# A change to a kernel

A Trainium2 kernel in Tile for eight cores. Each change is traced through the code before it is run; then its result is given, and at the end why.

## The inputs

From the reference program:

~~~python
kernel_name = 'mk_seq_preln_d2_jaxref_r8_ad51bc'
~~~

The reference program's inputs, by name, type and shape, before any split over the cores:

~~~text
L0_attn_x: bfloat16 [2, 1024, 128]
L0_attn_ln_gamma: bfloat16 [128]
L0_attn_ln_beta: bfloat16 [128]
L0_attn_w_qkv: bfloat16 [128, 3072]
L0_attn_w_out: bfloat16 [1024, 128]
L0_ffn_switch_w: bfloat16 [128, 8]
L0_ffn_switch_b: bfloat16 [8]
L0_ffn_w1: bfloat16 [8, 128, 512]
L0_ffn_b1: bfloat16 [8, 512]
L0_ffn_w2: bfloat16 [8, 512, 128]
L0_ffn_b2: bfloat16 [8, 128]
L1_attn_Wq: bfloat16 [128, 128]
L1_attn_bq: bfloat16 [128]
L1_attn_Wk: bfloat16 [128, 128]
L1_attn_bk: bfloat16 [128]
L1_attn_Wv: bfloat16 [128, 128]
L1_attn_bv: bfloat16 [128]
L1_attn_Wo: bfloat16 [128, 128]
L1_attn_bo: bfloat16 [128]
L1_ffn_W_r: bfloat16 [128, 128]
L1_ffn_W_k: bfloat16 [128, 128]
L1_ffn_W_v: bfloat16 [128, 128]
L1_ffn_mu_r: bfloat16 [128]
L1_ffn_mu_k: bfloat16 [128]
~~~

## The kernel

This version passes the check below. Parts that the changes do not touch are left out, as marked.

~~~python
import numpy as np
import ml_dtypes
from concourse import mybir, bass
from concourse.libnrt import get_dma_mask_from_physical, logical_to_physical_core_id
ACT = mybir.ActivationFunctionType
ALU = mybir.AluOpType
BF = mybir.dt.bfloat16
F32 = mybir.dt.float32
AX = mybir.AxisListType
POOL = mybir.EngineType.Pool
GROUPS = [list(range(8))]
HALVES = [[0, 1, 2, 3], [4, 5, 6, 7]]
EPS = 1e-5
def input_shard_spec():
    return {"L0_attn_x": ("core_a", None, None)}
def _bf(a):
    return np.ascontiguousarray(a, dtype=np.float32).astype(ml_dtypes.bfloat16)
def _rope_tables():
    inv = 1.0 / 10000.0 ** (np.arange(0, 64, 2, dtype=np.float32) / 64.0)
    pos = np.maximum(np.arange(1024, dtype=np.float32) - 1.0, 0.0)
    ang = inv[:, None] * pos[None, :]
    c, s = np.cos(ang), np.sin(ang)
# ... lines 23 to 56 left out
CHUNKS = [(0, 4), (4, 2), (6, 2)]
def kernel(tc, ins, outs):
    nc = tc.nc
    out = outs[0]
    V, S, G, T = nc.vector, nc.scalar, nc.gpsimd, nc.tensor
    x = ins["L0_attn_x"]
    NCH = len(CHUNKS)
# ... lines 64 to 67 left out
    sb = tc.alloc_tile_pool(name="sb", bufs=1)
    wk = tc.alloc_tile_pool(name="wk", bufs=3)
    psS = tc.alloc_tile_pool(name="psS", bufs=2, space=bass.MemoryType.PSUM)
    psV = tc.alloc_tile_pool(name="psV", bufs=1, space=bass.MemoryType.PSUM)
    psM = tc.alloc_tile_pool(name="psM", bufs=2, space=bass.MemoryType.PSUM)
    def mk(shape, dt, name):
        return sb.tile(shape, dt, name=name)
    def misc(shape, dt=F32):
        return psM.tile(shape, dt, tag="m", name="m")
    sched = tc.manual_schedule(
        engines={mybir.EngineType.PE, mybir.EngineType.Activation, mybir.EngineType.DVE}
# ... lines 79 to 87 left out
    W = mk([128, 3, 256], BF, "W")
# ... lines 89 to 106 left out
    for c, (m0, nm) in enumerate(CHUNKS):
# ... lines 108 to 114 left out
    WO = mk([128, 8, 128], BF, "WO")
# ... lines 116 to 121 left out
    W1 = mk([128, 8, 512], BF, "W1")
    nc.sync.dma_start(out=W1[:], in_=ins["L0_ffn_w1"].rearrange("e c f -> c e f"))
    B1 = mk([8, 512], BF, "B1")
# ... lines 125 to 142 left out
    def heat(n):
        d = psS.tile([128, 2, 512], F32, name="s")
        for _ in range(n):
            T.matmul(d[:, 0, :], warm[:, 0:128], warm[:], start=True, stop=True)
# ... lines 147 to 149 left out
    VT = mk([128, 8, 4, 65], BF, "VT")
    G.memset(VT[:, :, :, 64:65], 1.0)
    VX = mk([128, 8, 4, 128], BF, "VX")
# ... lines 153 to 177 left out
    def ln0_scale(h):
        for m in range(4 * h, 4 * h + 4):
            xz = xzs[m] = mk([128, 128], BF, f"xz{m}")
            V.tensor_scalar(xz[:], xa[:, m, :], mv[:, m, 0:1], rs[:, m:m + 1], ALU.subtract, ALU.mult)
# ... lines 182 to 191 left out
                S.activation(xnT[:, o], pf, ACT.Identity, bias=gbf[:, 1:2], scale=gbf[:, 0:1])
    QT = [mk([128, 1024], BF, f"QT{p}") for p in range(2)]
    KT = [mk([128, 1024], BF, f"KT{p}") for p in range(2)]
    def qk_proj(s, p, h, dst, early=True):
        o = slice(512 * h, 512 * h + 512)
        wa = W[:, s, 128 * p:128 * p + 128]
        wb = Wsw[:, s, 2 * p:2 * p + 2, :, :].rearrange("p h u c -> p (h u c)")
        t1 = wk.tile([128, 2, 512], BF, name="t1")
        a = psS.tile([128, 2, 512], F32, name="s")
        T.matmul(a[:, 0, :], wa, xnT[:, o], start=True, stop=True)
        T.matmul(a[:, 1, :], wb, xnT[:, o], start=True, stop=True)
        t0 = wk.tile([128, 2, 512], BF, name="t0")
        for i in range(2):
            S.copy(t0[:, i, :], a[:, i, :])
            V.tensor_mul(t1[:, i, :], t0[:, i, :], rope[:, i, o])
        V.tensor_add(dst[:, o], t1[:, 0, :], t1[:, 1, :])
    def qk_late(s, p, h, dst):
        o = slice(512 * h, 512 * h + 512)
        wa = W[:, s, 128 * p:128 * p + 128]
        wb = Wsw[:, s, 2 * p:2 * p + 2, :, :].rearrange("p h u c -> p (h u c)")
        t1 = wk.tile([128, 2, 512], BF, name="t1")
        for i, w in enumerate((wa, wb)):
            a = misc([128, 512])
            T.matmul(a[:], w, xnT[:, o], start=True, stop=True)
            V.tensor_mul(t1[:, i, :], a[:], rope[:, i, o])
            if i == 1:
                (V if (s, p, h) == (1, 0, 1) else G).tensor_add(dst[:, o], t1[:, 0, :], t1[:, 1, :])
            yield
    def v_proj(t2_, act=False):
        a = misc([128, 2, 256])
        for i in range(2):
            t = 2 * t2_ + i
            T.matmul(a[:, i, :], xnT[:, 128 * t:128 * t + 128], W[:, 2, :], start=True, stop=True)
        o = VT[:, 2 * t2_:2 * t2_ + 2, :, 0:64]
        i_ = a[:].rearrange("p t (h c) -> p t h c", h=4)
        if act:
            S.copy(o, i_)
        else:
            V.tensor_copy(o, i_)
# ... lines 231 to 233 left out
    ln0_scale(0)
    ln0_out(0)
    ln0_scale(1)
    qk_proj(0, 0, 0, QT[0], early=True)
    qk_proj(1, 0, 0, KT[0], early=True)
    ln0_out(1)
    v_proj(0, act=True)
    def rest_proj():
        yield from qk_late(1, 0, 1, KT[0])
        v_proj(1)
        yield
        v_proj(2)
        yield
        v_proj(3)
        yield
        for args in ((0, 1, 0, QT[1]), (1, 1, 0, KT[1]), (1, 1, 1, KT[1]), (0, 0, 1, QT[0]), (0, 1, 1, QT[1])):
            for _ in qk_late(*args):
                yield
                yield
    WT = mk([128, 7, 128], BF, "WT")
    colf = mk([128, 5], F32, "colf")
    swf = mk([128, 8], F32, "swf")
# ... lines 256 to 260 left out
    def consts():
        V.tensor_copy(ccf[:], ccst[:, 256:259])
        V.tensor_copy(amf[:], amask)
        V.tensor_copy(swf[:], sw[:])
        G.memset(onef[:], 1.0)
        V.tensor_copy(rowf[:], rows[:])
        for e in range(8):
            G.memset(iota[:, e:e + 1], float(e))
        yield
        for g0, g1 in ((0, 4), (4, 7)):
            pw = misc([128, 4, 128], BF)
            for i in range(g0, g1):
                T.transpose(pw[:, i - g0, :], Wraw[:, i, :], ident)
            V.tensor_copy(WT[:, g0:g1, :], pw[:, 0:g1 - g0, :])
            yield
        V.tensor_copy(colf[:], cols[:])
        yield
    def group_send(srcs, dst, dst_of):
        with tc.collective(replica_groups=GROUPS, shared_outs=[dst], sems=1, alternate_barrier_sems=True) as cc:
            (r,) = cc.sems
            for arm in tc.SwitchCoreId([POOL], n=128):
                me = arm.logical % 8
                base = arm.logical - me
                g0 = me - me % 4
                phys = [logical_to_physical_core_id(base + g0 + k, node_id_4=arm.node_id_4) for k in range(4)]
                masks = _masks4(arm.pa.phys, phys)
                cc.remote_dma_fused([
                    bass.RemoteDMATransfer(
                        srcs=[bass.Src(srcs(k))],
                        dsts=[bass.Dst(dst_of(me % 4, k), rid=arm.pa.rid, pnc=phys[k] % 8, write_sem=r.sem)],
                        dma_engine_mask=masks[k],
                    )
                    for k in range(4)
                ])
            cc.wait_inc(r, 16, acquire=[dst])
    def layer_norm(xt, n, o):
        s6 = wk.tile([128, 6], F32, name="s6")
        m2 = wk.tile([128, 2], F32, name="m2")
        r1 = wk.tile([128, 1], F32, name="r1")
        ve = wk.tile([128, 1], F32, name="ve")
        V.bn_stats(s6[0:n, :], xt)
        V.bn_aggr(m2[0:n, :], s6[0:n, :])
        V.tensor_scalar(ve[0:n, :], m2[0:n, 1:2], EPS, None, ALU.add)
        G.tensor_tensor(r1[0:n, :], ve[0:n, :], mhalf[0:n, 0:1], ALU.pow)
        V.tensor_scalar(o, xt, m2[0:n, 0:1], r1[0:n, 0:1], ALU.subtract, ALU.mult)
    def ln_steps(xt, n, o, extra=None):
        s6 = wk.tile([128, 6], F32, name="s6")
        m2 = wk.tile([128, 2], F32, name="m2")
        r1 = wk.tile([128, 1], F32, name="r1")
        ve = wk.tile([128, 1], F32, name="ve")
        V.bn_stats(s6[0:n, :], xt)
        V.bn_aggr(m2[0:n, :], s6[0:n, :])
        V.tensor_scalar(ve[0:n, :], m2[0:n, 1:2], EPS, None, ALU.add)
        G.tensor_tensor(r1[0:n, :], ve[0:n, :], mhalf[0:n, 0:1], ALU.pow)
        if extra:
            extra()
        yield
        V.tensor_scalar(o, xt, m2[0:n, 0:1], r1[0:n, 0:1], ALU.subtract, ALU.mult)
        yield
    RC = [[mk([128, 128 * nm], BF, f"R{c}{p}") for p in range(2)] for c, (m0, nm) in enumerate(CHUNKS)]
    def pipeline(work, scores, values, ready):
        i, q = 0, []
        while i < len(work) or q:
            if i < len(work) and ready(work[i]):
                q.append((work[i], scores(*work[i])))
                i += 1
                yield
                if len(q) < 3 and i < len(work) and ready(work[i]):
                    continue
            if q:
                w, pt = q.pop(0)
                values(*w, pt)
            yield
    def attn_all():
        pvs = {}
        def scores(c, p, u):
            m0, nm = CHUNKS[c]
            nq = 128 * nm
            per = 4 // nm
            s = psS.tile([128, 2, 512], F32, name="s")
            for i in range(per):
                t = per * u + i
                for a in range(2):
                    T.matmul(
                        s[:, a, nq * i:nq * i + nq], KT[p][64 * a:64 * a + 64, 128 * t:128 * t + 128],
                        QT[p][64 * a:64 * a + 64, 128 * m0:128 * m0 + nq],
                        start=True, stop=True, tile_position=(64 * a, 0), skip_group_check=True,
                    )
            pt = wk.tile([128, 2, per, nq], BF, name="pt")
            S.activation(pt[:].rearrange("p a i q -> p a (i q)"), s[:, :, 0:per * nq], ACT.Exp, scale=0.125)
            return pt
        def values(c, p, u, pt):
            m0, nm = CHUNKS[c]
            per = 4 // nm
            if u == 0:
                pvs[c, p] = [psV.tile([128, 4, 65], F32, name=f"pv{a}") for a in range(2)]
# ... lines 357 to 367 left out
            cx = wk.tile([128, 4, 2, 64], BF, name="cx")
            for a in range(2):
                rc = wk.tile([128, 4], F32, name="rc")
# ... lines 371 to 374 left out
            cf = cx[:].rearrange("p m a c -> p (m a c)")
            R = RC[c][p]
            group_send(lambda k: cf[32 * k:32 * k + 32, 0:128 * nm], R[:], lambda me, k: R[32 * me:32 * me + 32, :])
        work = [(c, p, u) for c in range(NCH) for p in range(2) for u in range(2 * CHUNKS[c][1])]
        yield from pipeline(work, scores, values, lambda w: True)
    x2 = [mk([32 * nm, 128], F32, f"x2{c}") for c, (m0, nm) in enumerate(CHUNKS)]
    pay = [mk([128, 34 * nm], BF, f"pay{c}") for c, (m0, nm) in enumerate(CHUNKS)]
    HT = [mk([128, 4, 34 * nm], BF, f"HT{c}") for c, (m0, nm) in enumerate(CHUNKS)]
    halo_src = mk([128, 2, 9], BF, "halo_src")
    G.memset(halo_src[:, :, 0:1], 0.0)
    def tail(c, idle):
        m0, nm = CHUNKS[c]
        n = 32 * nm
        def evac(o, i, alt):
            if idle and alt:
                S.copy(o, i)
            else:
                V.tensor_copy(o, i)
        cts = []
        for p in range(2):
            pt = misc([128, 4, 128], BF)
            for m in range(nm):
                T.transpose(pt[:, m, :], RC[c][p][:, 128 * m:128 * m + 128], ident)
            ct = wk.tile([128, 4, 4, 32], BF, name="ct")
            V.tensor_copy(
                ct[:, :, 0:nm, :].rearrange("p h m r -> p m h r"),
                pt[:, 0:nm, :].rearrange("p m (h r) -> p m h r", h=4),
            )
            cts.append(ct)
            yield
        po = misc([128, 128])
        for p in range(2):
            for hg in range(4):
                T.matmul(
                    po[0:n, :], cts[p][:, hg, 0:nm, :].rearrange("p m r -> p (m r)"), WO[:, 2 * hg + p, :],
                    start=(hg + p == 0), stop=(hg + p == 4), skip_group_check=True,
                )
        x1 = wk.tile([128, 128], F32, name="x1")[0:n, :]
        V.tensor_add(x1, po[0:n, :], xo[c][:])
        yield
        tt = wk.tile([128, 128], F32, name="tt")[0:n, :]
        yield from ln_steps(x1, n, tt)
        tb = wk.tile([128, 128], BF, name="tb")[0:n, :]
        V.tensor_copy(tb, tt)
        ptf = misc([128, 128])
        T.transpose(ptf[:, 0:n], tt, idf[0:n, 0:n])
        tTf = wk.tile([128, 128], F32, name="tTf")
        V.tensor_copy(tTf[:, 0:n], ptf[:, 0:n])
        yield
        pl = misc([128, 8])
        T.matmul(pl[0:n, :], tTf[:, 0:n], swf[:], start=True, stop=False)
        T.matmul(pl[0:n, :], onef[:, 0:n], rowf[:, 0:8], start=False, stop=True)
        lg = wk.tile([128, 8], F32, name="lg")[0:n, :]
        V.tensor_copy(lg, pl[0:n, :])
        mx = wk.tile([128, 8], F32, name="mx")[0:n, :]
        ix = wk.tile([128, 8], mybir.dt.uint32, name="ix")[0:n, :]
        V.max_with_indices(mx, ix, lg)
        ixf = wk.tile([128, 1], F32, name="ixf")[0:n, :]
        V.tensor_copy(ixf, ix[:, 0:1])
        mask = wk.tile([128, 8], BF, name="mask")[0:n, :]
        V.tensor_scalar(mask, iota[0:n, :], ixf, None, ALU.is_equal)
        yield
        dm = wk.tile([128, 8, 128], BF, name="dm")
        te = wk.tile([128, 8, 128], BF, name="te")
        for h in range(2):
            e0 = slice(4 * h, 4 * h + 4)
            V.tensor_mul(
                dm[0:n, e0, 0:n], ident[0:n, 0:n].unsqueeze(1).to_broadcast([n, 4, n]),
                mask[:, e0].unsqueeze(2).to_broadcast([n, 4, n]),
            )
        nm_ = wk.tile([128, 1], F32, name="nm")[0:n, :]
        V.tensor_scalar(nm_, mx[:, 0:1], -1.0, None, ALU.mult)
        yield
        pes = []
        for h in range(2):
            e0 = slice(4 * h, 4 * h + 4)
            pe = misc([128, 4, 128])
            T.matmul(pe[:, :, 0:n], tb, dm[0:n, e0, 0:n], start=True, stop=True)
            evac(te[:, e0, 0:n], pe[:, :, 0:n], h == 0)
            yield
        ex = wk.tile([128, 8], F32, name="ex")[0:n, :]
        den = wk.tile([128, 1], F32, name="den")[0:n, :]
        S.activation(ex, lg, ACT.Exp, bias=nm_, accum_out=den)
        pm = misc([8, 128], BF)
        T.transpose(pm[:, 0:n], mask, ident[0:n, 0:n])
        mT = wk.tile([8, 128], BF, name="mT")[:, 0:n]
        V.tensor_copy(mT, pm[:, 0:n])
        gate = wk.tile([128, 1], F32, name="gate")[0:n, :]
        V.reciprocal(gate, den)
        gm = wk.tile([128, 8], F32, name="gm")[0:n, :]
        V.tensor_scalar(gm, mask, gate, 0.5, ALU.mult, ALU.mult)
        yield
        gl = wk.tile([128, 4, 128], BF, name="gl")
        xhs, ths = [], []
        for h in range(2):
            ph = misc([128, 2, 128])
            for f2 in range(2):
                f = 2 * h + f2
                for e in range(8):
                    T.matmul(
                        ph[:, f2, 0:n], W1[:, e, 128 * f:128 * f + 128], te[:, e, 0:n], start=(e == 0), stop=False
                    )
                T.matmul(ph[:, f2, 0:n], B1[:, 128 * f:128 * f + 128], mT, start=False, stop=True)
                if f2 == 0:
                    yield
            xh = wk.tile([128, 2, 128], BF, name="xh")[:, :, 0:n]
            evac(xh, ph[:, :, 0:n], True)
            sq = wk.tile([128, 2, 128], BF, name="sq")[:, :, 0:n]
            V.tensor_mul(sq, xh, xh)
            V.tensor_scalar(sq, sq, 0.044715, 1.0, ALU.mult, ALU.add)
            V.tensor_mul(sq, sq, xh)
            yield
            th = wk.tile([128, 2, 128], BF, name="th")[:, :, 0:n]
            S.activation(th, sq, ACT.Tanh, scale=0.7978845608028654)
            xhs.append(xh)
            ths.append(th)
        pb = misc([128, 128])
        T.matmul(pb[0:n, :], mT, B2[:], start=True, stop=True)
        xc = x2[c][:]
        V.scalar_tensor_tensor(xc, pb[0:n, :], gate, x1, ALU.mult, ALU.add)
        for h in range(2):
            V.scalar_tensor_tensor(gl[:, 2 * h:2 * h + 2, 0:n], ths[h], 1.0, xhs[h], ALU.add, ALU.mult)
        yield
        for h in range(2):
            py = misc([128, 4, 128])
            for f in range(4):
                T.matmul(
                    py[0:n].rearrange("p e d -> p (e d)"), gl[:, f, 0:n], W2[:, 4 * h:4 * h + 4, f, :],
                    start=(f == 0), stop=(f == 3),
                )
            for e in range(4):
                V.scalar_tensor_tensor(xc, py[0:n, e, :], gm[:, 4 * h + e:4 * h + e + 1], xc, ALU.mult, ALU.add)
            yield
        x2b = wk.tile([128, 128], BF, name="x2b")[0:n, :]
        h2 = wk.tile([128, 128], BF, name="h2")[0:n, :]
        yield from ln_steps(xc, n, h2, lambda: V.tensor_copy(x2b, xc))
        pt = misc([128, 2, 128], BF)
        T.transpose(pt[:, 1, 0:n], x2b, ident[0:n, 0:n])
        T.transpose(pt[:, 0, 0:n], h2, ident[0:n, 0:n])
        pc = pay[c]
        evac(pc[:, 0:n], pt[:, 0, 0:n], True)
        hl = halo_src[:, :, m0 + 1:m0 + nm + 1]
        V.tensor_copy(hl, pt[:, :, 0:n].rearrange("p u (m r) -> p u m r", r=32)[:, :, :, 31])
        hs = wk.tile([128, 2, 4], F32, name="hs")[:, :, 0:nm]
        V.tensor_scalar(hs, halo_src[:, :, m0:m0 + nm], ccf[:, 0:1], None, ALU.mult)
        V.scalar_tensor_tensor(
            pc[:, n:n + 2 * nm].rearrange("p (u m) -> p u m", u=2), hl, ccf[:, 1:2], hs, ALU.mult, ALU.add
        )
        H = HT[c]
        group_send(lambda k: pc[:], H[:], lambda me, k: H[:, (me - k) % 4, :])
        yield
    Q4 = [mk([128, 4, 33 * nm], BF, f"Q4{c}") for c, (m0, nm) in enumerate(CHUNKS)]
    K1 = mk([128, 8, 128], BF, "K1")
    KA = mk([128, 8, 128], BF, "KA")
    KB = mk([128, 8, 128], BF, "KB")
    VM = mk([128, 8, 128], BF, "VM")
    VXv = VX[:].rearrange("p t a (g b d) -> p t a g b d", g=4, b=4)
    done = set()
    def prep(c, idle):
        m0, nm = CHUNKS[c]
        n = 32 * nm
        H = HT[c]
# ... lines 537 to 543 left out
            V.tensor_scalar(ko[:, 2:4], ki[:, 2:4], colf[:, 1:2], None, ALU.add)
        else:
            V.tensor_scalar(ko, ki, colf[:, 1:2], None, ALU.add)
        yield
        pq = misc([128, 4, 33])
        T.matmul(pq[:, 0:nm, 1:33], WT[:, 0, :], H[:, 0, 0:n], start=True, stop=True, skip_group_check=True)
        T.matmul(pq[:, 0:nm, 0], WT[:, 0, :], H[:, 3, n:n + nm], start=True, stop=True, skip_group_check=True)
        for a in range(4):
            V.tensor_scalar(
                Q4[c][:, a, :], pq[:, 0:nm, :].rearrange("p m r -> p (m r)"), colf[:, 0:1], amf[:, a:a + 1],
                ALU.add, ALU.mult,
            )
        yield
        V.tensor_mul(KA[:, ms, :], K1[:, ms, :], ccst[:, 0:128].unsqueeze(1).to_broadcast([128, nm, 128]))
        (V if idle else G).tensor_mul(
            KB[:, ms, :], K1[:, ms, :], ccst[:, 128:256].unsqueeze(1).to_broadcast([128, nm, 128])
        )
        yield
        pvv = misc([128, 4, 128])
        for m in range(nm):
            for s in range(4):
# ... lines 565 to 573 left out
        for a in range(4):
            V.tensor_copy(VXv[:, ms, a, :, a, :], Vv[:, :, :, a, :])
        done.add(c)
        yield
    nd = []
    started = set()
    def pv_mm(o, bank, quads, lhs, rhs, tp):
        st_ = any((bank, q) not in started for q in quads)
        started.update((bank, q) for q in quads)
        T.matmul(o, lhs, rhs, start=st_, stop=False, tile_position=tp, skip_group_check=True)
    left = {}
    def wait_window(c):
        while left.get(c, 1):
            yield
    def window_all():
        def chunks_of(c):
            m0, nm = CHUNKS[c]
            items = [(t, m) for t in range(m0 + nm) for m in range(max(t, m0), m0 + nm)]
            return [items[i:i + 3] for i in range(0, len(items), 3)]
# ... lines 593 to 601 left out
        def scores(c, ch, gp):
            m0, nm = CHUNKS[c]
            s = psS.tile([128, 2, 512], F32, name="s")
            sv = s[:, :, 0:396].rearrange("p g (a c) -> p g a c", a=4)
            for t, m, k, off in runs_of(ch):
                parts = [(K1, 33 * (m - m0), 33 * off, 33 * k)]
                if m == t:
                    q0 = 33 * (m - m0)
                    parts = [(KA, q0 + 1, 33 * off + 1, 32), (KB, q0, 33 * off, 1)]
                    if k > 1:
                        parts.append((K1, q0 + 33, 33 * off + 33, 33 * (k - 1)))
                for lhs, q0, o0, w in parts:
                    for gi in range(2):
                        g = 2 * gp + gi
                        T.matmul(
                            sv[:, gi, :, o0:o0 + w], lhs[32 * g:32 * g + 32, t, :],
                            Q4[c][32 * g:32 * g + 32, :, q0:q0 + w],
                            start=True, stop=True, tile_position=(32 * g, 0), skip_group_check=True,
                        )
            w = 33 * len(ch)
            pt = wk.tile([128, 2, 4, 99], BF, name="pt1")
            S.activation(pt[:, :, :, 0:w], sv[:, :, :, 0:w], ACT.Exp, scale=float(8.0 ** -0.5))
            return pt
        def values(c, ch, gp, pt):
            if not nd:
                nd.extend(psV.tile([128, 264], F32, name=f"pv{a}") for a in range(2))
# ... lines 628 to 643 left out
            left[c] -= 1
        work = [(c, ch, gp) for c in range(NCH) for ch in chunks_of(c) for gp in range(2)]
        left.update({c: sum(w[0] == c for w in work) for c in range(NCH)})
        yield from pipeline(work, scores, values, lambda w: w[0] in done)
    def masked(c):
        num, dnm = nd
        m0, nm = CHUNKS[c]
        for t in range(m0 + 1, 8):
            hi = min(t, m0 + nm)
            o = slice(33 * m0, 33 * hi)
            rhs = cst[:, 260:260 + 33 * (hi - m0)]
            pv_mm(num[:, o], 0, range(4), VM[:, t, :], rhs, None)
            pv_mm(dnm[:, o], 1, range(4), ones, rhs, None)
        yield
    bob = rows[:, 8:136]
    qd = [nc.sync, nc.scalar]
    def finish(c):
        yield from wait_window(c)
        num, dnm = nd
        m0, nm = CHUNKS[c]
        n, w = 32 * nm, 33 * nm
        o = slice(33 * m0, 33 * m0 + w)
        rd = wk.tile([128, 132], F32, name="rd")[:, 0:w]
        V.reciprocal(rd[0:64], dnm[64:128, o])
        V.reciprocal(rd[64:128], dnm[0:64, o])
        V.tensor_mul(rd, num[:, o], rd)
        rv = rd.rearrange("p (m r) -> p m r", r=33)
        c8 = wk.tile([128, 4], BF, name="c8")[:, 0:nm]
        V.tensor_scalar(c8, rv[:, :, 0], colf[:, 2:3], None, ALU.add)
        cT = wk.tile([128, 128], BF, name="cT")[:, 0:n]
        V.tensor_scalar(cT.rearrange("p (m r) -> p m r", r=32), rv[:, :, 1:33], colf[:, 2:3], None, ALU.add)
        h3T = wk.tile([128, 4, 33], BF, name="h3T")[:, 0:nm, :]
        yield
        p8 = misc([4, 128])[0:nm, :]
        T.matmul(p8, c8, WT[:, 3, :], start=True, stop=False)
        T.matmul(p8, HT[c][:, 3, n + nm:n + 2 * nm], ident, start=False, stop=False)
        T.matmul(p8, ones[0:1, 0:nm], bob, start=False, stop=True)
        px = misc([128, 128])[0:n, :]
        T.matmul(px, cT, WT[:, 3, :], start=True, stop=False)
        T.matmul(px, ones[0:1, 0:n], bob, start=False, stop=True)
        x8 = wk.tile([4, 128], F32, name="x8")[0:nm, :]
        V.tensor_copy(x8, p8)
        x3 = wk.tile([128, 128], F32, name="x3")[0:n, :]
        V.tensor_add(x3, px, x2[c][:])
        h3 = wk.tile([128, 128], BF, name="h3")[0:n, :]
        layer_norm(x3, n, h3)
        h8 = wk.tile([4, 128], BF, name="h8")[0:nm, :]
        layer_norm(x8, nm, h8)
        yield
        pt = misc([128, 128], BF)[:, 0:n]
        T.transpose(pt, h3, ident[0:n, 0:n])
        V.tensor_copy(h3T[:, :, 1:33], pt.rearrange("p (m r) -> p m r", r=32))
# ... lines 696 to 699 left out
            V.tensor_copy(h3T[:, 1:nm, 0], p8t[:, 1:nm])
        else:
            V.tensor_copy(h3T[:, :, 0], p8t)
        dx = wk.tile([128, 4, 32], BF, name="dx")[:, 0:nm, :]
        V.tensor_sub(dx, h3T[:, :, 1:33], h3T[:, :, 0:32])
        xr = wk.tile([128, 128], BF, name="xr")[:, 0:n]
        xk = wk.tile([128, 128], BF, name="xk")[:, 0:n]
        for dst, i in ((xk, 4), (xr, 3)):
            V.scalar_tensor_tensor(
                dst.rearrange("p (m r) -> p m r", r=32), dx, colf[:, i:i + 1], h3T[:, :, 0:32], ALU.mult, ALU.add
            )
        yield
        pk = misc([128, 128])[:, 0:n]
        T.matmul(pk, WT[:, 5, :], xk, start=True, stop=True)
        pr = misc([128, 128])[0:n, :]
        T.matmul(pr, xr, WT[:, 4, :], start=True, stop=True)
        rl = wk.tile([128, 128], F32, name="rl")[:, 0:n]
        V.tensor_scalar(rl, pk, 0.0, None, ALU.max)
        ka = wk.tile([128, 128], BF, name="ka")[:, 0:n]
        V.tensor_mul(ka, rl, rl)
        sg = wk.tile([128, 128], F32, name="sg")[0:n, :]
        S.activation(sg, pr, ACT.Tanh, scale=0.5)
        V.tensor_scalar(sg, sg, 0.5, 0.5, ALU.mult, ALU.add)
        yield
        pw = misc([128, 128])[0:n, :]
        T.matmul(pw, ka, WT[:, 6, :], start=True, stop=True)
        V.tensor_mul(sg, sg, pw)
        fin = mk([n, 128], BF, f"fin{c}")
        V.tensor_add(fin[:], sg, x3)
        yield
        allo = mk([n, 8, 128], BF, f"allo{c}")
        with tc.collective(replica_groups=GROUPS, shared_outs=[allo[:]], sems=1) as cc:
            (r,) = cc.sems
# ... lines 733 to 738 left out
            for b in range(2):
                (qd[i % 2] if c == NCH - 1 else nc.sync).dma_start(out=ov[b, m0 + m], in_=av[32 * m:32 * m + 32, b])
                i += 1
        yield
    def chain(*gs):
        for g in gs:
            yield from g
    def run(g):
        for _ in g:
            pass
    def weave(main, side, ratio=1):
        side_on = True
        for _ in main:
            for _ in range(ratio):
                if side_on and next(side, 1) == 1:
                    side_on = False
        return side
    def skip(n):
        for _ in range(n):
            yield
    def main():
        yield from attn_all()
        yield from window_all()
    sides = [
        (1, 1, rest_proj()),
        (26, 1, consts()),
        (40, 1, chain(tail(0, False), skip(7), prep(0, False))),
        (56, 1, chain(tail(1, True), skip(7), prep(1, True))),
        (72, 1, chain(tail(2, True), skip(7), prep(2, True), masked(0), finish(0), masked(1), finish(1), masked(2),
                     finish(2))),
    ]
    pos, live = 0, dict(enumerate(sides))
    m = main()
    on = True
    while on or live:
        if on and next(m, 1) == 1:
            on = False
        pos += 1
        for k, (start, every, g) in list(live.items()):
            if pos >= start and (pos - start) % every == 0 or not on:
                if next(g, 1) == 1:
                    del live[k]
    sched.__exit__(None, None, None)
    for pool in (psM, psV, psS, wk, sb):
        pool.release()
~~~

## The check

Each version is built for the chip and then run in the instruction-level simulator with its race detector on. The run must end, and the outputs must be finite and agree with the reference within bounds. A version can fail by a data race, a semaphore race, a deadlock, NaN or inf, wrong values, a read of memory that it has not written, or a refusal by the build. The simulator fills memory that was never written with NaN and refuses most reads of bytes that still belong to an earlier tile. Tile gives a tile its slot at its first write; tiles of one tag take their slots in the order in which the code first writes them, while other ready work may be reordered; a deadlock over slots is found when the kernel is built.

## Change 1, to the kernel above

~~~diff
--- before.py
+++ after.py
@@ -1,3 +1,4 @@
+import itertools
 import numpy as np
 import ml_dtypes
 from concourse import mybir, bass
@@ -72,6 +73,9 @@
     psM = tc.alloc_tile_pool(name="psM", bufs=2, space=bass.MemoryType.PSUM)
     def mk(shape, dt, name):
         return sb.tile(shape, dt, name=name)
+    count = itertools.count()
+    def tk(shape, dt, name):
+        return sb.tile(shape, dt, name=f"{name}_{next(count)}")
     def misc(shape, dt=F32):
         return psM.tile(shape, dt, tag="m", name="m")
     sched = tc.manual_schedule(
@@ -216,7 +220,7 @@
             V.tensor_mul(t1[:, i, :], a[:], rope[:, i, o])
             if i == 1:
                 (V if (s, p, h) == (1, 0, 1) else G).tensor_add(dst[:, o], t1[:, 0, :], t1[:, 1, :])
-            yield
+            yield 640
     def v_proj(t2_, act=False):
         a = misc([128, 2, 256])
         for i in range(2):
@@ -240,16 +244,11 @@
     v_proj(0, act=True)
     def rest_proj():
         yield from qk_late(1, 0, 1, KT[0])
-        v_proj(1)
-        yield
-        v_proj(2)
-        yield
-        v_proj(3)
-        yield
+        for i in range(1, 4):
+            v_proj(i)
+            yield 640
         for args in ((0, 1, 0, QT[1]), (1, 1, 0, KT[1]), (1, 1, 1, KT[1]), (0, 0, 1, QT[0]), (0, 1, 1, QT[1])):
-            for _ in qk_late(*args):
-                yield
-                yield
+            yield from qk_late(*args)
     WT = mk([128, 7, 128], BF, "WT")
     colf = mk([128, 5], F32, "colf")
     swf = mk([128, 8], F32, "swf")
@@ -266,15 +265,15 @@
         V.tensor_copy(rowf[:], rows[:])
         for e in range(8):
             G.memset(iota[:, e:e + 1], float(e))
-        yield
+        yield 600
         for g0, g1 in ((0, 4), (4, 7)):
             pw = misc([128, 4, 128], BF)
             for i in range(g0, g1):
                 T.transpose(pw[:, i - g0, :], Wraw[:, i, :], ident)
             V.tensor_copy(WT[:, g0:g1, :], pw[:, 0:g1 - g0, :])
-            yield
+            yield 600
         V.tensor_copy(colf[:], cols[:])
-        yield
+        yield 600
     def group_send(srcs, dst, dst_of):
         with tc.collective(replica_groups=GROUPS, shared_outs=[dst], sems=1, alternate_barrier_sems=True) as cc:
             (r,) = cc.sems
@@ -294,43 +293,46 @@
                 ])
             cc.wait_inc(r, 16, acquire=[dst])
     def layer_norm(xt, n, o):
-        s6 = wk.tile([128, 6], F32, name="s6")
-        m2 = wk.tile([128, 2], F32, name="m2")
-        r1 = wk.tile([128, 1], F32, name="r1")
-        ve = wk.tile([128, 1], F32, name="ve")
+        s6 = tk([128, 6], F32, name="s6")
+        m2 = tk([128, 2], F32, name="m2")
+        r1 = tk([128, 1], F32, name="r1")
+        ve = tk([128, 1], F32, name="ve")
         V.bn_stats(s6[0:n, :], xt)
         V.bn_aggr(m2[0:n, :], s6[0:n, :])
         V.tensor_scalar(ve[0:n, :], m2[0:n, 1:2], EPS, None, ALU.add)
         G.tensor_tensor(r1[0:n, :], ve[0:n, :], mhalf[0:n, 0:1], ALU.pow)
         V.tensor_scalar(o, xt, m2[0:n, 0:1], r1[0:n, 0:1], ALU.subtract, ALU.mult)
     def ln_steps(xt, n, o, extra=None):
-        s6 = wk.tile([128, 6], F32, name="s6")
-        m2 = wk.tile([128, 2], F32, name="m2")
-        r1 = wk.tile([128, 1], F32, name="r1")
-        ve = wk.tile([128, 1], F32, name="ve")
+        s6 = tk([128, 6], F32, name="s6")
+        m2 = tk([128, 2], F32, name="m2")
+        r1 = tk([128, 1], F32, name="r1")
+        ve = tk([128, 1], F32, name="ve")
         V.bn_stats(s6[0:n, :], xt)
         V.bn_aggr(m2[0:n, :], s6[0:n, :])
         V.tensor_scalar(ve[0:n, :], m2[0:n, 1:2], EPS, None, ALU.add)
         G.tensor_tensor(r1[0:n, :], ve[0:n, :], mhalf[0:n, 0:1], ALU.pow)
         if extra:
             extra()
-        yield
+        yield 1500
         V.tensor_scalar(o, xt, m2[0:n, 0:1], r1[0:n, 0:1], ALU.subtract, ALU.mult)
-        yield
+        yield 450
     RC = [[mk([128, 128 * nm], BF, f"R{c}{p}") for p in range(2)] for c, (m0, nm) in enumerate(CHUNKS)]
-    def pipeline(work, scores, values, ready):
+    def pipeline(work, scores, values, ready, ns):
         i, q = 0, []
         while i < len(work) or q:
             if i < len(work) and ready(work[i]):
                 q.append((work[i], scores(*work[i])))
                 i += 1
-                yield
+                yield ns // 2
                 if len(q) < 3 and i < len(work) and ready(work[i]):
                     continue
             if q:
                 w, pt = q.pop(0)
                 values(*w, pt)
-            yield
+                yield ns // 2
+            else:
+                yield 100
+    sent = set()
     def attn_all():
         pvs = {}
         def scores(c, p, u):
@@ -375,8 +377,9 @@
             cf = cx[:].rearrange("p m a c -> p (m a c)")
             R = RC[c][p]
             group_send(lambda k: cf[32 * k:32 * k + 32, 0:128 * nm], R[:], lambda me, k: R[32 * me:32 * me + 32, :])
+            sent.add((c, p))
         work = [(c, p, u) for c in range(NCH) for p in range(2) for u in range(2 * CHUNKS[c][1])]
-        yield from pipeline(work, scores, values, lambda w: True)
+        yield from pipeline(work, scores, values, lambda w: True, 940)
     x2 = [mk([32 * nm, 128], F32, f"x2{c}") for c, (m0, nm) in enumerate(CHUNKS)]
     pay = [mk([128, 34 * nm], BF, f"pay{c}") for c, (m0, nm) in enumerate(CHUNKS)]
     HT = [mk([128, 4, 34 * nm], BF, f"HT{c}") for c, (m0, nm) in enumerate(CHUNKS)]
@@ -392,16 +395,19 @@
                 V.tensor_copy(o, i)
         cts = []
         for p in range(2):
+            while (c, p) not in sent:
+                yield 100
+            yield 3300
             pt = misc([128, 4, 128], BF)
             for m in range(nm):
                 T.transpose(pt[:, m, :], RC[c][p][:, 128 * m:128 * m + 128], ident)
-            ct = wk.tile([128, 4, 4, 32], BF, name="ct")
+            ct = tk([128, 4, 4, 32], BF, name="ct")
             V.tensor_copy(
                 ct[:, :, 0:nm, :].rearrange("p h m r -> p m h r"),
                 pt[:, 0:nm, :].rearrange("p m (h r) -> p m h r", h=4),
             )
             cts.append(ct)
-            yield
+        yield 900
         po = misc([128, 128])
         for p in range(2):
             for hg in range(4):
@@ -409,82 +415,84 @@
                     po[0:n, :], cts[p][:, hg, 0:nm, :].rearrange("p m r -> p (m r)"), WO[:, 2 * hg + p, :],
                     start=(hg + p == 0), stop=(hg + p == 4), skip_group_check=True,
                 )
-        x1 = wk.tile([128, 128], F32, name="x1")[0:n, :]
+        x1 = tk([128, 128], F32, name="x1")[0:n, :]
         V.tensor_add(x1, po[0:n, :], xo[c][:])
-        yield
-        tt = wk.tile([128, 128], F32, name="tt")[0:n, :]
+        yield 600
+        tt = tk([128, 128], F32, name="tt")[0:n, :]
         yield from ln_steps(x1, n, tt)
-        tb = wk.tile([128, 128], BF, name="tb")[0:n, :]
+        tb = tk([128, 128], BF, name="tb")[0:n, :]
         V.tensor_copy(tb, tt)
         ptf = misc([128, 128])
         T.transpose(ptf[:, 0:n], tt, idf[0:n, 0:n])
-        tTf = wk.tile([128, 128], F32, name="tTf")
+        tTf = tk([128, 128], F32, name="tTf")
         V.tensor_copy(tTf[:, 0:n], ptf[:, 0:n])
-        yield
+        yield 800
         pl = misc([128, 8])
         T.matmul(pl[0:n, :], tTf[:, 0:n], swf[:], start=True, stop=False)
         T.matmul(pl[0:n, :], onef[:, 0:n], rowf[:, 0:8], start=False, stop=True)
-        lg = wk.tile([128, 8], F32, name="lg")[0:n, :]
+        lg = tk([128, 8], F32, name="lg")[0:n, :]
         V.tensor_copy(lg, pl[0:n, :])
-        mx = wk.tile([128, 8], F32, name="mx")[0:n, :]
-        ix = wk.tile([128, 8], mybir.dt.uint32, name="ix")[0:n, :]
+        mx = tk([128, 8], F32, name="mx")[0:n, :]
+        ix = tk([128, 8], mybir.dt.uint32, name="ix")[0:n, :]
         V.max_with_indices(mx, ix, lg)
-        ixf = wk.tile([128, 1], F32, name="ixf")[0:n, :]
+        ixf = tk([128, 1], F32, name="ixf")[0:n, :]
         V.tensor_copy(ixf, ix[:, 0:1])
-        mask = wk.tile([128, 8], BF, name="mask")[0:n, :]
+        mask = tk([128, 8], BF, name="mask")[0:n, :]
         V.tensor_scalar(mask, iota[0:n, :], ixf, None, ALU.is_equal)
-        yield
-        dm = wk.tile([128, 8, 128], BF, name="dm")
-        te = wk.tile([128, 8, 128], BF, name="te")
+        yield 1300
+        dm = tk([128, 8, 128], BF, name="dm")
+        te = tk([128, 8, 128], BF, name="te")
         for h in range(2):
             e0 = slice(4 * h, 4 * h + 4)
             V.tensor_mul(
                 dm[0:n, e0, 0:n], ident[0:n, 0:n].unsqueeze(1).to_broadcast([n, 4, n]),
                 mask[:, e0].unsqueeze(2).to_broadcast([n, 4, n]),
             )
-        nm_ = wk.tile([128, 1], F32, name="nm")[0:n, :]
+        nm_ = tk([128, 1], F32, name="nm")[0:n, :]
         V.tensor_scalar(nm_, mx[:, 0:1], -1.0, None, ALU.mult)
-        yield
+        yield 900
         pes = []
         for h in range(2):
             e0 = slice(4 * h, 4 * h + 4)
             pe = misc([128, 4, 128])
             T.matmul(pe[:, :, 0:n], tb, dm[0:n, e0, 0:n], start=True, stop=True)
             evac(te[:, e0, 0:n], pe[:, :, 0:n], h == 0)
-            yield
-        ex = wk.tile([128, 8], F32, name="ex")[0:n, :]
-        den = wk.tile([128, 1], F32, name="den")[0:n, :]
+            yield 500
+        ex = tk([128, 8], F32, name="ex")[0:n, :]
+        den = tk([128, 1], F32, name="den")[0:n, :]
         S.activation(ex, lg, ACT.Exp, bias=nm_, accum_out=den)
         pm = misc([8, 128], BF)
         T.transpose(pm[:, 0:n], mask, ident[0:n, 0:n])
-        mT = wk.tile([8, 128], BF, name="mT")[:, 0:n]
+        mT = tk([8, 128], BF, name="mT")[:, 0:n]
         V.tensor_copy(mT, pm[:, 0:n])
-        gate = wk.tile([128, 1], F32, name="gate")[0:n, :]
+        gate = tk([128, 1], F32, name="gate")[0:n, :]
         V.reciprocal(gate, den)
-        gm = wk.tile([128, 8], F32, name="gm")[0:n, :]
+        gm = tk([128, 8], F32, name="gm")[0:n, :]
         V.tensor_scalar(gm, mask, gate, 0.5, ALU.mult, ALU.mult)
-        yield
-        gl = wk.tile([128, 4, 128], BF, name="gl")
+        yield 700
+        gl = tk([128, 4, 128], BF, name="gl")
         xhs, ths = [], []
         for h in range(2):
-            ph = misc([128, 2, 128])
-            for f2 in range(2):
-                f = 2 * h + f2
-                for e in range(8):
-                    T.matmul(
-                        ph[:, f2, 0:n], W1[:, e, 128 * f:128 * f + 128], te[:, e, 0:n], start=(e == 0), stop=False
-                    )
-                T.matmul(ph[:, f2, 0:n], B1[:, 128 * f:128 * f + 128], mT, start=False, stop=True)
-                if f2 == 0:
-                    yield
-            xh = wk.tile([128, 2, 128], BF, name="xh")[:, :, 0:n]
-            evac(xh, ph[:, :, 0:n], True)
-            sq = wk.tile([128, 2, 128], BF, name="sq")[:, :, 0:n]
+            xh = tk([128, 2, 128], BF, name="xh")[:, :, 0:n]
+            for fs in ((0, 1),) if idle else ((0,), (1,)):
+                ph = misc([128, 2, 128])
+                for f2 in fs:
+                    f = 2 * h + f2
+                    for e in range(8):
+                        T.matmul(
+                            ph[:, f2, 0:n], W1[:, e, 128 * f:128 * f + 128], te[:, e, 0:n], start=(e == 0), stop=False
+                        )
+                    T.matmul(ph[:, f2, 0:n], B1[:, 128 * f:128 * f + 128], mT, start=False, stop=True)
+                fs_ = slice(fs[0], fs[-1] + 1)
+                evac(xh[:, fs_], ph[:, fs_, 0:n], True)
+                if fs == (0,):
+                    yield 900
+            sq = tk([128, 2, 128], BF, name="sq")[:, :, 0:n]
             V.tensor_mul(sq, xh, xh)
             V.tensor_scalar(sq, sq, 0.044715, 1.0, ALU.mult, ALU.add)
             V.tensor_mul(sq, sq, xh)
-            yield
-            th = wk.tile([128, 2, 128], BF, name="th")[:, :, 0:n]
+            yield 1500
+            th = tk([128, 2, 128], BF, name="th")[:, :, 0:n]
             S.activation(th, sq, ACT.Tanh, scale=0.7978845608028654)
             xhs.append(xh)
             ths.append(th)
@@ -494,7 +502,8 @@
         V.scalar_tensor_tensor(xc, pb[0:n, :], gate, x1, ALU.mult, ALU.add)
         for h in range(2):
             V.scalar_tensor_tensor(gl[:, 2 * h:2 * h + 2, 0:n], ths[h], 1.0, xhs[h], ALU.add, ALU.mult)
-        yield
+        yield 1500
+        xd = tk([128, 128], F32, name="xd")[0:n, :]
         for h in range(2):
             py = misc([128, 4, 128])
             for f in range(4):
@@ -502,11 +511,18 @@
                     py[0:n].rearrange("p e d -> p (e d)"), gl[:, f, 0:n], W2[:, 4 * h:4 * h + 4, f, :],
                     start=(f == 0), stop=(f == 3),
                 )
-            for e in range(4):
-                V.scalar_tensor_tensor(xc, py[0:n, e, :], gm[:, 4 * h + e:4 * h + e + 1], xc, ALU.mult, ALU.add)
-            yield
-        x2b = wk.tile([128, 128], BF, name="x2b")[0:n, :]
-        h2 = wk.tile([128, 128], BF, name="h2")[0:n, :]
+            for i in range(4):
+                e = 4 * h + i
+                if e == 1:
+                    V.tensor_scalar(xd, py[0:n, i, :], gm[:, e:e + 1], None, ALU.mult)
+                else:
+                    o = xd if i % 2 else xc
+                    V.scalar_tensor_tensor(o, py[0:n, i, :], gm[:, e:e + 1], o, ALU.mult, ALU.add)
+            if h == 0:
+                yield 1000
+        V.tensor_add(xc, xc, xd)
+        x2b = tk([128, 128], BF, name="x2b")[0:n, :]
+        h2 = tk([128, 128], BF, name="h2")[0:n, :]
         yield from ln_steps(xc, n, h2, lambda: V.tensor_copy(x2b, xc))
         pt = misc([128, 2, 128], BF)
         T.transpose(pt[:, 1, 0:n], x2b, ident[0:n, 0:n])
@@ -515,14 +531,14 @@
         evac(pc[:, 0:n], pt[:, 0, 0:n], True)
         hl = halo_src[:, :, m0 + 1:m0 + nm + 1]
         V.tensor_copy(hl, pt[:, :, 0:n].rearrange("p u (m r) -> p u m r", r=32)[:, :, :, 31])
-        hs = wk.tile([128, 2, 4], F32, name="hs")[:, :, 0:nm]
+        hs = tk([128, 2, 4], F32, name="hs")[:, :, 0:nm]
         V.tensor_scalar(hs, halo_src[:, :, m0:m0 + nm], ccf[:, 0:1], None, ALU.mult)
         V.scalar_tensor_tensor(
             pc[:, n:n + 2 * nm].rearrange("p (u m) -> p u m", u=2), hl, ccf[:, 1:2], hs, ALU.mult, ALU.add
         )
         H = HT[c]
         group_send(lambda k: pc[:], H[:], lambda me, k: H[:, (me - k) % 4, :])
-        yield
+        yield 3600
     Q4 = [mk([128, 4, 33 * nm], BF, f"Q4{c}") for c, (m0, nm) in enumerate(CHUNKS)]
     K1 = mk([128, 8, 128], BF, "K1")
     KA = mk([128, 8, 128], BF, "KA")
@@ -544,7 +560,7 @@
             V.tensor_scalar(ko[:, 2:4], ki[:, 2:4], colf[:, 1:2], None, ALU.add)
         else:
             V.tensor_scalar(ko, ki, colf[:, 1:2], None, ALU.add)
-        yield
+        yield 400
         pq = misc([128, 4, 33])
         T.matmul(pq[:, 0:nm, 1:33], WT[:, 0, :], H[:, 0, 0:n], start=True, stop=True, skip_group_check=True)
         T.matmul(pq[:, 0:nm, 0], WT[:, 0, :], H[:, 3, n:n + nm], start=True, stop=True, skip_group_check=True)
@@ -553,12 +569,12 @@
                 Q4[c][:, a, :], pq[:, 0:nm, :].rearrange("p m r -> p (m r)"), colf[:, 0:1], amf[:, a:a + 1],
                 ALU.add, ALU.mult,
             )
-        yield
+        yield 400
         V.tensor_mul(KA[:, ms, :], K1[:, ms, :], ccst[:, 0:128].unsqueeze(1).to_broadcast([128, nm, 128]))
         (V if idle else G).tensor_mul(
             KB[:, ms, :], K1[:, ms, :], ccst[:, 128:256].unsqueeze(1).to_broadcast([128, nm, 128])
         )
-        yield
+        yield 400
         pvv = misc([128, 4, 128])
         for m in range(nm):
             for s in range(4):
@@ -574,7 +590,7 @@
         for a in range(4):
             V.tensor_copy(VXv[:, ms, a, :, a, :], Vv[:, :, :, a, :])
         done.add(c)
-        yield
+        yield 400
     nd = []
     started = set()
     def pv_mm(o, bank, quads, lhs, rhs, tp):
@@ -584,7 +600,8 @@
     left = {}
     def wait_window(c):
         while left.get(c, 1):
-            yield
+            yield 100
+        yield 400
     def window_all():
         def chunks_of(c):
             m0, nm = CHUNKS[c]
@@ -644,7 +661,8 @@
             left[c] -= 1
         work = [(c, ch, gp) for c in range(NCH) for ch in chunks_of(c) for gp in range(2)]
         left.update({c: sum(w[0] == c for w in work) for c in range(NCH)})
-        yield from pipeline(work, scores, values, lambda w: w[0] in done)
+        yield from pipeline(work, scores, values, lambda w: w[0] in done, 760)
+    masked_done = set()
     def masked(c):
         num, dnm = nd
         m0, nm = CHUNKS[c]
@@ -654,26 +672,29 @@
             rhs = cst[:, 260:260 + 33 * (hi - m0)]
             pv_mm(num[:, o], 0, range(4), VM[:, t, :], rhs, None)
             pv_mm(dnm[:, o], 1, range(4), ones, rhs, None)
-        yield
+        masked_done.add(c)
+        yield 300
     bob = rows[:, 8:136]
     qd = [nc.sync, nc.scalar]
     def finish(c):
         yield from wait_window(c)
+        while c not in masked_done:
+            yield 100
         num, dnm = nd
         m0, nm = CHUNKS[c]
         n, w = 32 * nm, 33 * nm
         o = slice(33 * m0, 33 * m0 + w)
-        rd = wk.tile([128, 132], F32, name="rd")[:, 0:w]
+        rd = tk([128, 132], F32, name="rd")[:, 0:w]
         V.reciprocal(rd[0:64], dnm[64:128, o])
         V.reciprocal(rd[64:128], dnm[0:64, o])
         V.tensor_mul(rd, num[:, o], rd)
         rv = rd.rearrange("p (m r) -> p m r", r=33)
-        c8 = wk.tile([128, 4], BF, name="c8")[:, 0:nm]
+        c8 = tk([128, 4], BF, name="c8")[:, 0:nm]
         V.tensor_scalar(c8, rv[:, :, 0], colf[:, 2:3], None, ALU.add)
-        cT = wk.tile([128, 128], BF, name="cT")[:, 0:n]
+        cT = tk([128, 128], BF, name="cT")[:, 0:n]
         V.tensor_scalar(cT.rearrange("p (m r) -> p m r", r=32), rv[:, :, 1:33], colf[:, 2:3], None, ALU.add)
-        h3T = wk.tile([128, 4, 33], BF, name="h3T")[:, 0:nm, :]
-        yield
+        h3T = tk([128, 4, 33], BF, name="h3T")[:, 0:nm, :]
+        yield 2200
         p8 = misc([4, 128])[0:nm, :]
         T.matmul(p8, c8, WT[:, 3, :], start=True, stop=False)
         T.matmul(p8, HT[c][:, 3, n + nm:n + 2 * nm], ident, start=False, stop=False)
@@ -681,15 +702,15 @@
         px = misc([128, 128])[0:n, :]
         T.matmul(px, cT, WT[:, 3, :], start=True, stop=False)
         T.matmul(px, ones[0:1, 0:n], bob, start=False, stop=True)
-        x8 = wk.tile([4, 128], F32, name="x8")[0:nm, :]
+        x8 = tk([4, 128], F32, name="x8")[0:nm, :]
         V.tensor_copy(x8, p8)
-        x3 = wk.tile([128, 128], F32, name="x3")[0:n, :]
+        x3 = tk([128, 128], F32, name="x3")[0:n, :]
         V.tensor_add(x3, px, x2[c][:])
-        h3 = wk.tile([128, 128], BF, name="h3")[0:n, :]
+        h3 = tk([128, 128], BF, name="h3")[0:n, :]
         layer_norm(x3, n, h3)
-        h8 = wk.tile([4, 128], BF, name="h8")[0:nm, :]
+        h8 = tk([4, 128], BF, name="h8")[0:nm, :]
         layer_norm(x8, nm, h8)
-        yield
+        yield 2600
         pt = misc([128, 128], BF)[:, 0:n]
         T.transpose(pt, h3, ident[0:n, 0:n])
         V.tensor_copy(h3T[:, :, 1:33], pt.rearrange("p (m r) -> p m r", r=32))
@@ -700,33 +721,33 @@
             V.tensor_copy(h3T[:, 1:nm, 0], p8t[:, 1:nm])
         else:
             V.tensor_copy(h3T[:, :, 0], p8t)
-        dx = wk.tile([128, 4, 32], BF, name="dx")[:, 0:nm, :]
+        dx = tk([128, 4, 32], BF, name="dx")[:, 0:nm, :]
         V.tensor_sub(dx, h3T[:, :, 1:33], h3T[:, :, 0:32])
-        xr = wk.tile([128, 128], BF, name="xr")[:, 0:n]
-        xk = wk.tile([128, 128], BF, name="xk")[:, 0:n]
+        xr = tk([128, 128], BF, name="xr")[:, 0:n]
+        xk = tk([128, 128], BF, name="xk")[:, 0:n]
         for dst, i in ((xk, 4), (xr, 3)):
             V.scalar_tensor_tensor(
                 dst.rearrange("p (m r) -> p m r", r=32), dx, colf[:, i:i + 1], h3T[:, :, 0:32], ALU.mult, ALU.add
             )
-        yield
+        yield 1200
         pk = misc([128, 128])[:, 0:n]
         T.matmul(pk, WT[:, 5, :], xk, start=True, stop=True)
         pr = misc([128, 128])[0:n, :]
         T.matmul(pr, xr, WT[:, 4, :], start=True, stop=True)
-        rl = wk.tile([128, 128], F32, name="rl")[:, 0:n]
+        rl = tk([128, 128], F32, name="rl")[:, 0:n]
         V.tensor_scalar(rl, pk, 0.0, None, ALU.max)
-        ka = wk.tile([128, 128], BF, name="ka")[:, 0:n]
+        ka = tk([128, 128], BF, name="ka")[:, 0:n]
         V.tensor_mul(ka, rl, rl)
-        sg = wk.tile([128, 128], F32, name="sg")[0:n, :]
+        sg = tk([128, 128], F32, name="sg")[0:n, :]
         S.activation(sg, pr, ACT.Tanh, scale=0.5)
         V.tensor_scalar(sg, sg, 0.5, 0.5, ALU.mult, ALU.add)
-        yield
+        yield 900
         pw = misc([128, 128])[0:n, :]
         T.matmul(pw, ka, WT[:, 6, :], start=True, stop=True)
         V.tensor_mul(sg, sg, pw)
         fin = mk([n, 128], BF, f"fin{c}")
         V.tensor_add(fin[:], sg, x3)
-        yield
+        yield 500
         allo = mk([n, 8, 128], BF, f"allo{c}")
         with tc.collective(replica_groups=GROUPS, shared_outs=[allo[:]], sems=1) as cc:
             (r,) = cc.sems
@@ -739,45 +760,38 @@
             for b in range(2):
                 (qd[i % 2] if c == NCH - 1 else nc.sync).dma_start(out=ov[b, m0 + m], in_=av[32 * m:32 * m + 32, b])
                 i += 1
-        yield
+        yield 100
+    def main():
+        yield from attn_all()
+        yield from window_all()
     def chain(*gs):
         for g in gs:
             yield from g
-    def run(g):
-        for _ in g:
-            pass
-    def weave(main, side, ratio=1):
-        side_on = True
-        for _ in main:
-            for _ in range(ratio):
-                if side_on and next(side, 1) == 1:
-                    side_on = False
-        return side
-    def skip(n):
-        for _ in range(n):
-            yield
-    def main():
-        yield from attn_all()
-        yield from window_all()
-    sides = [
-        (1, 1, rest_proj()),
-        (26, 1, consts()),
-        (40, 1, chain(tail(0, False), skip(7), prep(0, False))),
-        (56, 1, chain(tail(1, True), skip(7), prep(1, True))),
-        (72, 1, chain(tail(2, True), skip(7), prep(2, True), masked(0), finish(0), masked(1), finish(1), masked(2),
-                     finish(2))),
-    ]
-    pos, live = 0, dict(enumerate(sides))
-    m = main()
-    on = True
-    while on or live:
-        if on and next(m, 1) == 1:
-            on = False
-        pos += 1
-        for k, (start, every, g) in list(live.items()):
-            if pos >= start and (pos - start) % every == 0 or not on:
-                if next(g, 1) == 1:
-                    del live[k]
+    sides = [[0, g] for g in (
+        chain(rest_proj(), consts(), tail(0, False), prep(0, False)),
+        chain(tail(1, True), prep(1, True)),
+        chain(tail(2, True), prep(2, True), masked(0), masked(1), masked(2)),
+        finish(0),
+        finish(1),
+        finish(2),
+    )]
+    clock, m = 0, main()
+    while m or sides:
+        if m:
+            d = next(m, None)
+            if d is None:
+                m = None
+            else:
+                clock += d
+        if not m and sides:
+            clock = max(clock, min(s[0] for s in sides))
+        for s in list(sides):
+            if s[0] <= clock:
+                d = next(s[1], None)
+                if d is None:
+                    sides.remove(s)
+                else:
+                    s[0] = clock + d
     sched.__exit__(None, None, None)
     for pool in (psM, psV, psS, wk, sb):
         pool.release()
~~~

### Trace

1. Hunks in order.
   - `import itertools`; `tk` makes tiles in pool `sb` (bufs=1) under a counted name.
   - `qk_late`, `rest_proj`, `consts`: each yield now carries a number. `rest_proj` loses the second bare `yield` per `qk_late` step.
   - `layer_norm`, `ln_steps`: four small tiles move from `wk` to `tk`.
   - `pipeline`: takes `ns`, yields `ns // 2`, and yields 100 when nothing is ready. `sent` is added and filled in `attn_all`.
   - `tail`: waits on `sent`. Its tiles go through `tk`, `ph` is split when not idle, and expert sums are split over `xc` and the new `xd`.
   - `prep`, `masked`, `finish`: numbered yields; `masked_done` is added; tiles go through `tk`.
   - The driver: `pos` and fixed starts give way to `clock`, with six side lists all starting at 0.

2. Space. Per tail the moved tiles come to about 13.5 KB per partition: `ct` 2×1024, `dm` and `te` 2048 each, `gl` 1024, `xh`, `sq` and `th` 2×512 each, and smaller ones. Three tails and three `finish` calls take about 56 KB. The same tags held three slots each in `wk`, roughly 50 KB, so growth is small: mainly second copies of `ct`, `xh`, `sq`, `th`, plus `xd`. No space finding.

3. Is a `psM` slot held across a yield while two others are wanted? In the non-idle `tail`, `ph` is now written and evacuated before `yield 900`. In the idle form, both `f2` trips and `evac` run with no yield between. `p8` and `px`, and then `pk` and `pr`, are two tiles in one unbroken stretch and two slots exist. The printed lines show no tile `m` crossing a yield. Closed there; the left-out lines of `prep` and `finish` are not judged.

4. `xd`: for `h == 0`, `i == 1`, `e` is 1 and `V.tensor_scalar(xd, ...)` writes it. The trip before, `e == 0`, updates `xc`. The first read-modify of `xd` is `e == 3`, after that write. For `h == 1`, `e` runs 4 to 7 and never equals 1. `V.tensor_add(xc, xc, xd)` folds the halves before `ln_steps`. One PSUM operand per instruction. Closed.

5. Split `ph`: with `fs = (1,)`, `ph[:, 1, 0:n]` is written and `ph[:, 1:2, 0:n]` read, so the unwritten half is not touched. `xh[:, fs_]` gets both halves before `V.tensor_mul(sq, xh, xh)`. Closed.

6. Main order under the new driver. `pipeline` over `attn_all` yields 940 // 2 = 470 each time. Trip 1 runs `scores` for item 0 (s0), and `len(q) < 3` makes it `continue`. Trip 2 is s1, trip 3 is s2. Now `len(q)` is 3, so trip 4 is values v0, trip 5 s3, trip 6 v1, trip 7 s4. Hence item k ≥ 2 is scored on main trip 2k−1, and v_k falls on trip 2k+4. After trip n the clock is 470n.

7. Side 0 begins with `rest_proj`. Its time starts at 0, so after trip 1 (clock 470) it runs step R1 and becomes due at 470 + 640 = 1110. After trip 2 the clock is 940, not due. After trip 3 it is 1410: R2 runs, due at 2050. Trip 4 gives 1880, not due; trip 5 gives 2350: R3 runs. So the 640 is rounded up to 940 by the main granularity, and Rj runs after main trip 2j−1.

8. Contents: R1 and R2 are the two halves of `qk_late(1, 0, 1, KT[0])`. R3, R4 and R5 are `v_proj(1)` to `v_proj(3)`. R6 and R7 are `QT[1]` half 0. R8 and R9 are `KT[1]` half 0. R10 and R11 are `KT[1]` half 1, and so on. A destination is written only at `i == 1`, the second step of each pair.

9. Does each reader come after its writer? `KT[0]` columns 512 up: written in R2, after trip 3; item 4 (`u = 4`, t = 4) is scored on trip 7. Fine. `v_proj(1)` gives t = 2, 3 after trip 5; v2 runs on trip 8. Fine. `v_proj(2)` after trip 7, v4 on trip 12; `v_proj(3)` after trip 9, v6 on trip 16. Fine.

10. Next, p = 1. The work list gives chunk 0 eight units per p (`2 * CHUNKS[c][1]` = 8), so item 8 is (0, 1, 0), scored on trip 2·8−1 = 15 at clock 7050. It reads `KT[p][64 * a:64 * a + 64, 128 * t:128 * t + 128]` with p = 1, t = 0, and `QT[1]` columns 0:512. `QT[1]` half 0 is written in R7, after trip 13. `KT[1]` half 0 is written in R9, after trip 17. The reader is emitted two main trips before its writer.

11. Can another line supply those bytes? The printed calls before the loop are `qk_proj(0, 0, 0, QT[0])` and `qk_proj(1, 0, 0, KT[0])`, so only p = 0. The printed writer of `KT[1]` is `qk_late` inside `rest_proj`. No gate protects the read: `attn_all` passes `lambda w: True`. Tile draws dependencies from the order of code, so a write emitted later becomes a write after the read, not a producer for it. `KT[1]` is a bufs=1 tile with its own name, and its first write is R9's `G.tensor_add`.

12. The old driver, as a check of the count: one side step per main trip, and two yields per `qk_late` step. `QT[1]` completed at R8 and `KT[1]` half 0 at R12, after trip 12, ahead of trip 15. The old order holds; the new one, at one side step per two trips, does not.

13. Later places, briefly. `KT[1]` half 1 completes in R11, after trip 21, and item 12 is scored on trip 23, in order. `finish` waits on `left` and `masked_done` before unpacking `nd`. `sent` is filled in `values`, after `group_send`. Neither is met earlier.

14. Weighing: steps 10 and 11 are fixed by the counts in the code, not by run-time chance, since the emission order is computed when the kernel is built. The `scores` matmuls for item (0, 1, 0) address `KT[1]` before any instruction has written it. The forecast is a read of unwritten memory, reported at that read; a NaN would only be its consequence.

Verdict before the run: it reads memory that it has not written, or goes out of bounds (chance of passing: 4 in 100).

### Result

The version read memory that it had not written, or went out of bounds.

~~~text
concourse.bass_interp.WorkerFailure: Worker process crashed during simulation: 1 (exit code 1), 2 (exit code 1), 3 (exit code 1), 4 (exit code 1), 5 (exit code 1), 6 (exit code 1), 7 (exit code 1), 8 (exit code 1)
Worker 1 raised RuntimeError: Attempt to read data for sbuf tensor KT1_204 (id: 39) accessed memory that's uninitialized
(The other workers' errors are in this exception's `raised`, and on stderr.)
~~~

## Trying a fix

Step 10 found this fault: KT1_204 in the message is KT[1], read by item (0, 1, 0) on main trip 15, before R9. A repair must emit R9 by trip 14; a ready gate would leave the side chain late, so the 640 itself is cut to at most 470.

~~~diff
--- before.py
+++ after.py
@@ -221,5 +221,5 @@
             if i == 1:
                 (V if (s, p, h) == (1, 0, 1) else G).tensor_add(dst[:, o], t1[:, 0, :], t1[:, 1, :])
-            yield 640
+            yield 450
     def v_proj(t2_, act=False):
         a = misc([128, 2, 256])
@@ -247,5 +247,5 @@
         for i in range(1, 4):
             v_proj(i)
-            yield 640
+            yield 450
         for args in ((0, 1, 0, QT[1]), (1, 1, 0, KT[1]), (1, 1, 1, KT[1]), (0, 0, 1, QT[0]), (0, 1, 1, QT[1])):
             yield from qk_late(*args)
~~~

With 450 below the main step of 470, Rj follows trip j: R9 after trip 9, R11 after trip 11, R15 after trip 15, all before their readers. Nothing gates tail(1) reading halo_src column 4, but tail(0) writes it near clock 39400 and tail(1) reads it near 43400. No tile `m` is newly held across a yield. The left-out lines and the collectives' new emission order remain the risk. Chance of passing: 77 in 100.

The patched version passed the check.

The run confirms that the shorter yields cure the read of unwritten memory; the patched version was not run on a chip. "A repair must emit R9 by trip 14" is too strong: a gate that held item 8 back would also order the read. The wider spacing of the projection steps is given up. `lambda w: True` still gates nothing, and `tail(1)` reads `halo_src` column 4 by clock order alone; both are places to mend. Neither hunk was tested alone.

## Why change 1 failed

A write must be emitted before its read: Tile orders accesses by the code's order, so a write emitted late waits for the read and cannot supply it. The rule comes from Tile's tracking of accesses, the refusal from the message. Before the change the fixed-step driver protected these lines, one side step to each main trip.

A chip is harmed (not run): by the code's order the scores use whatever bytes lay there before.

The trace in hindsight. Steps 10 and 11 decided it, and step 12's old-driver count also holds. Step 10's "at clock 7050" is the value after the trip: the scores are emitted while the clock still reads 6580, since `clock += d` follows `next(m, None)`. The order of read and write does not change. Step 6's trip 2k+4 for v_k holds only up to k = 29: once no scores are left, v30 and v31 fall on trips 63 and 64. No deciding count uses them.

Step 2's "roughly 50 KB" is about 45.4 KB for the printed tiles at three slots a tag. The growth from `ct`, `xh`, `sq`, `th` and `xd` is 9,216 bytes. The finding is untouched, and the patched version keeps these allocations and builds.

Step 3 set aside left-out lines of `prep` and `finish`, as step 2 in effect did with left-out tiles. The pass settles for the simulator the doubts over slots, `xd` and the split `ph`. No second fault was named.

Step 13 did not take up `halo_src`, which `tail(0)` writes and `tail(1)` reads from separate side lists. In the patched version the write comes first by count, with no gate.

To carry over. When generators are interleaved by a simulated clock instead of fixed steps, round each yield up to the main loop's tick, and check for every reader that its writer is emitted first or that a gate holds the reader back.
